# A change to a kernel

A Trainium2 kernel in raw Bass. Each change is traced through the code before it is run; then its result is given, and at the end why.

## The inputs

The reference program's inputs, by name, type and shape:

~~~text
x: float32 [4096, 256]
adj: float32 [4096, 4096]
L0_gnn_W1: float32 [256, 256]
L0_gnn_b1: float32 [256]
L0_gnn_asrc1: float32 [256]
L0_gnn_adst1: float32 [256]
L0_gnn_W2: float32 [256, 256]
L0_gnn_b2: float32 [256]
L0_gnn_asrc2: float32 [256]
L0_gnn_adst2: float32 [256]
L1_gnn_wq0: float32 [256, 256]
L1_gnn_bq0: float32 [256]
L1_gnn_wk0: float32 [256, 256]
L1_gnn_bk0: float32 [256]
L1_gnn_wv0: float32 [256, 256]
L1_gnn_bv0: float32 [256]
L1_gnn_wres: float32 [256, 256]
L1_gnn_bres: float32 [256]
L1_gnn_wq1: float32 [256, 256]
L1_gnn_bq1: float32 [256]
L1_gnn_wk1: float32 [256, 256]
L1_gnn_bk1: float32 [256]
L1_gnn_wv1: float32 [256, 256]
L1_gnn_bv1: float32 [256]
~~~

## The kernel

This version passes the check below. Parts that the changes do not touch are left out, as marked.

~~~python
import numpy as np
import concourse.bass as bass
from concourse import mybir
from contextlib import ExitStack
F32 = mybir.dt.float32
F32R = mybir.dt.float32r
BF16 = mybir.dt.bfloat16
ACT = mybir.ActivationFunctionType
ALU = mybir.AluOpType
AX = mybir.AxisListType
P = 128
N = 4096
D = 256
TILES = N // P
HALVES = D // P
CHUNK = 512
CHUNKS = N // CHUNK
BLOCKS = CHUNK // P
QUARTER = 1024
QUARTERS = N // QUARTER
CPQ = CHUNKS // QUARTERS
GROUP = 4
GROUPS = TILES // GROUP
SCALE = 1.0 / 16.0
SLOPE = 0.2
EPS = 1e-5
MASKED = -1e38
EXP_LAG = 2
GAT_LAG = 5
LOW_BY_PE = ((0, 1, 2, 4, 5, 6), (1, 2, 5, 6))
LAG = 3
class Signal:
    def __init__(self, sem, base):
        self.sem, self.base = sem, base
    def __call__(self, count):
        return self.sem, count + self.base
def due(count):
    return not isinstance(count, int) or count > 0
def steps(eng, body, first, steady, steady_end, last):
    for t in range(first, steady):
        body(t, t % 2)
    with eng.Fori(steady // 2, steady_end // 2) as u:
        body(2 * u, 0)
        body(2 * u + 1, 1)
    for t in range(steady_end, last):
        body(t, t % 2)
def exists(t):
    return not isinstance(t, int) or 0 <= t < TILES
def build(nc, x, adj, W1, b1, asrc1, adst1, W2, b2, asrc2, adst2,
          wq0, bq0, wk0, bk0, wv0, bv0, wres, bres, wq1, bq1, wk1, bk1, wv1, bv1, out):
    top = ExitStack()
    count = [0]
    def sem(name):
        count[0] += 1
        return top.enter_context(nc.semaphore(name))
    def scratch(name, shape, dt):
        return nc.dram_tensor(name, shape, dt, kind="Internal").ap()
    mask_dram = scratch("mask_scratch", (TILES, P, N), BF16)
# ... lines 59 to 63 left out
    with top:
        ident = top.enter_context(nc.sbuf_tensor("ident", [P, P], F32))
        ones = top.enter_context(nc.sbuf_tensor("ones", [P, P], F32))
        power = top.enter_context(nc.sbuf_tensor("power", [P, 1], F32))
        bank = [top.enter_context(nc.psum_tensor(f"bank{i}", [P, CHUNK], F32)) for i in range(8)]
        off_diag = top.enter_context(nc.sbuf_tensor("off_diag", [P, P], F32))
        neg_ident = top.enter_context(nc.sbuf_tensor("neg_ident", [P, P], F32R))
# ... lines 71 to 76 left out
        def sb(mem, name, shape, dt):
            return mem.enter_context(nc.sbuf_tensor(name, shape, dt))
        handles = {}
        def signal(name, a, total):
            if name not in handles:
                handles[name] = sem(name)
            return Signal(handles[name], a * total)
        def gat_layer(a):
            s = Space()
            with ExitStack() as kept:
                s.hv = sb(kept, f"g{a}_hv", [P, TILES, 2 * D], F32R)
                s.s_row = sb(kept, f"g{a}_s_row", [P, N], F32)
                s.d_col = sb(kept, f"g{a}_d_col", [P, TILES], F32)
                with ExitStack() as projection:
                    s.w_in = sb(projection, f"gp{a}_w_in", [P, HALVES, D], F32)
                    s.w_hi = sb(projection, f"gp{a}_w_hi", [P, HALVES, D], F32R)
                    s.w_lo = sb(projection, f"gp{a}_w_lo", [P, HALVES, D], F32R)
                    s.asrc = sb(projection, f"gp{a}_asrc", [P, D], F32)
                    s.adst = sb(projection, f"gp{a}_adst", [P, D], F32)
                    s.xin0 = sb(projection, f"gp{a}_xin0", [P, GROUP, D], F32)
                    s.xin1 = sb(projection, f"gp{a}_xin1", [P, GROUP, D], F32)
                    s.xt_hi = sb(projection, f"gp{a}_xt_hi", [P, HALVES, CHUNK], F32R)
                    s.xt_lo = sb(projection, f"gp{a}_xt_lo", [P, HALVES, CHUNK], F32R)
                    s.h = sb(projection, f"gp{a}_h", [P, GROUP, D], F32)
                    s.junk = sb(projection, f"gp{a}_junk", [P, D], F32)
                    s.s4 = sb(projection, f"gp{a}_s4", [P, GROUP], F32)
                    s.d4 = sb(projection, f"gp{a}_d4", [P, GROUP], F32)
                    s.diag = sb(projection, f"gp{a}_diag", [P, CHUNK], F32)
                with ExitStack() as main:
                    s.bias = sb(main, f"gm{a}_bias", [P, D], F32)
                    s.adj = sb(main, f"gm{a}_adj", [P, N], F32)
                    s.mask0 = sb(main, f"gm{a}_mask0", [P, N], BF16)
                    s.mask1 = sb(main, f"gm{a}_mask1", [P, N], BF16)
                    s.t0 = sb(main, f"gm{a}_t0", [P, N], F32)
                    s.t1 = sb(main, f"gm{a}_t1", [P, N], F32)
# ... lines 112 to 134 left out
            k.consts_in = signal("gp_consts_in", a, 3 * 16)
            k.x_in0 = signal("gp_x_in0", a, 8 * GROUPS)
            k.x_in1 = signal("gp_x_in1", a, 8 * GROUPS)
            k.w_hi_ready = signal("gp_w_hi_ready", a, 1)
            k.w_lo_ready = signal("gp_w_lo_ready", a, 1)
            k.xt_ready = signal("gp_xt_ready", a, HALVES * GROUPS)
            k.xt_hi_ready = signal("gp_xt_hi_ready", a, HALVES * GROUPS)
            k.xt_lo_ready = signal("gp_xt_lo_ready", a, HALVES * GROUPS)
            k.h_ready = signal("gp_h_ready", a, TILES)
            k.h_stored = signal("gp_h_stored", a, TILES)
            k.hv_hi_ready = signal("gp_hv_hi_ready", a, TILES)
            k.hv_lo_ready = signal("gp_hv_lo_ready", a, TILES)
            k.dots_ready = signal("gp_dots_ready", a, 2 * TILES)
            k.diag_ready = signal("gp_diag_ready", a, GROUPS)
            k.s_bcast_ready = signal("gp_s_bcast_ready", a, GROUPS)
            k.s_row_ready = signal("gp_s_row_ready", a, GROUPS)
            k.d_ready = signal("gp_d_ready", a, GROUPS)
            s.gm = k = Space()
            k.bias_in = signal("gm_bias_in", a, 16)
            k.adj_in0 = signal("gm_adj_in0", a, 16 * TILES)
# ... lines 155 to 294 left out
        att = [att_layer(a) for a in range(2)]
# ... lines 296 to 298 left out
        adj_quarters = adj.rearrange("(t p) (q n) -> t q p n", p=P, n=QUARTER)
        def node_tiles(t):
            return t.rearrange("(t p) d -> t p d", p=P)
        def node_groups(t):
            return t.rearrange("(g t p) d -> g p t d", p=P, t=GROUP)
        def on_all_partitions(v):
            return v.rearrange("(a d) -> a d", a=1).broadcast_to([P, v.shape[0]])
        def halves(w):
            return w.rearrange("(h p) d -> p h d", p=P)
        def behind(t, p, c, lag):
            return (t - 1, 1 - p, c - lag) if c >= lag else (t - 2, p, c - lag + CHUNKS)
        def apart(eng):
            eng.sem_inc(waits_passed, 1)
        def gp_over(eng, s, a):
            eng.wait_ge(*s.gp.h_ready(TILES))
            eng.wait_ge(*s.gp.hv_hi_ready(TILES))
            eng.wait_ge(*s.gp.hv_lo_ready(TILES))
            eng.wait_ge(*s.gp.s_row_ready(GROUPS))
            eng.wait_ge(*s.gp.d_ready(GROUPS))
            eng.wait_ge(*s.gp.s_bcast_ready(GROUPS))
        def gp_sync(sp, s, a):
            src, W, _, asrc, adst, _ = gat_args[a]
            sp.dma_start(s.w_in[:, :, :], halves(W)).then_inc(s.gp.consts_in.sem, 16)
            sp.dma_start(s.asrc[:, :], on_all_partitions(asrc)).then_inc(s.gp.consts_in.sem, 16)
            sp.dma_start(s.adst[:, :], on_all_partitions(adst)).then_inc(s.gp.consts_in.sem, 16)
            def load(g, p):
                if due(HALVES * (g - 1)):
                    sp.wait_ge(*s.gp.xt_ready(HALVES * (g - 1)))
                sp.dma_start([s.xin0, s.xin1][p][:, :, :], node_groups(src)[g]).then_inc([s.gp.x_in0, s.gp.x_in1][p].sem, 16)
            steps(sp, load, 0, 2, GROUPS, GROUPS)
        def gp_tensor(pe, s, a):
            pe.wait_ge(*s.gp.w_hi_ready(1))
            pe.wait_ge(*s.gp.w_lo_ready(1))
            def group(g, p):
                pe.wait_ge(*[s.gp.x_in0, s.gp.x_in1][p](8 * (g - p) + 16))
                if due(HALVES * (g - 1)):
                    pe.wait_ge(*s.gp.xt_hi_ready(HALVES * (g - 1)))
                if due(HALVES * (g - 1)):
                    pe.wait_ge(*s.gp.xt_lo_ready(HALVES * (g - 1)))
                xin = [s.xin0, s.xin1][p]
                for ch in range(HALVES):
                    for tt in range(GROUP):
                        last = nc.tensor.transpose(bank[2 * p + ch][:, tt * P:(tt + 1) * P],
                                                   xin[:, tt, ch * P:(ch + 1) * P], ident[:, :])
                    last.then_inc(s.gp.xt_ready.sem, 1)
                pe.wait_ge(*s.gp.xt_hi_ready(HALVES * (g + 1)))
                pe.wait_ge(*s.gp.xt_lo_ready(HALVES * (g + 1)))
                for tt in range(GROUP):
                    if due(GROUP * g + tt - 1):
                        pe.wait_ge(*s.gp.h_stored(GROUP * g + tt - 1))
                    o = bank[4 + tt % 2][:, 0:D]
                    c = slice(tt * P, (tt + 1) * P)
                    parts = [(x_, w_, ch) for ch in range(HALVES)
                             for x_, w_ in ((s.xt_hi, s.w_hi), (s.xt_hi, s.w_lo), (s.xt_lo, s.w_hi))]
                    for i, (x_, w_, ch) in enumerate(parts):
                        last = nc.tensor.matmul(o, x_[:, ch, c], w_[:, ch, :], start=i == 0, stop=i == len(parts) - 1)
                    last.then_inc(s.gp.h_ready.sem, 1)
                pe.wait_ge(*s.gp.diag_ready(g + 1))
                if due(g):
                    pe.wait_ge(*s.gp.s_row_ready(g))
                nc.tensor.matmul(bank[6][:, :], ones[:, :], s.diag[:, :], start=True, stop=True)\
                    .then_inc(s.gp.s_bcast_ready.sem, 1)
            steps(pe, group, 0, 2, GROUPS, GROUPS)
        def gp_scalar(act, s, a):
            act.wait_ge(*s.gp.consts_in(48))
            nc.scalar.activation(s.w_hi[:, :, :], s.w_in[:, :, :], ACT.Copy).then_inc(s.gp.w_hi_ready.sem, 1)
            def group(g, p):
                if due(GROUP * g):
                    act.wait_ge(*s.gp.h_ready(GROUP * g))
                for ch in range(HALVES):
                    act.wait_ge(*s.gp.xt_ready(HALVES * g + ch + 1))
                    nc.scalar.activation(s.xt_hi[:, ch, :], bank[2 * p + ch][:, :], ACT.Copy).then_inc(s.gp.xt_hi_ready.sem, 1)
                for tt in range(GROUP):
                    act.wait_ge(*s.gp.h_stored(GROUP * g + tt + 1))
                    apart(act)
                    nc.scalar.activation(s.hv[:, GROUP * g + tt, 0:D], s.h[:, tt, :], ACT.Copy)\
                        .then_inc(s.gp.hv_hi_ready.sem, 1)
                act.wait_ge(*s.gp.s_bcast_ready(g + 1))
                apart(act)
                nc.scalar.activation(s.s_row[:, bass.ds(g * CHUNK, CHUNK)], bank[6][:, :], ACT.Copy)\
                    .then_inc(s.gp.s_row_ready.sem, 1)
            steps(act, group, 0, 2, GROUPS, GROUPS)
        def gp_vector(dve, s, a):
            dve.wait_ge(*s.gp.w_hi_ready(1))
            nc.vector.tensor_tensor(s.w_lo[:, :, :], s.w_in[:, :, :], s.w_hi[:, :, :].bitcast(F32), ALU.subtract)\
                .then_inc(s.gp.w_lo_ready.sem, 1)
            def group(g, p):
                if due(GROUP * g):
                    dve.wait_ge(*s.gp.h_ready(GROUP * g))
                for ch in range(HALVES):
                    dve.wait_ge(*s.gp.xt_hi_ready(HALVES * g + ch + 1))
                    nc.vector.tensor_tensor(s.xt_lo[:, ch, :], bank[2 * p + ch][:, :],
                                            s.xt_hi[:, ch, :].bitcast(F32), ALU.subtract).then_inc(s.gp.xt_lo_ready.sem, 1)
                if due(GROUP * g):
                    dve.wait_ge(*s.gp.hv_hi_ready(GROUP * g))
                for tt in range(GROUP):
                    dve.wait_ge(*s.gp.h_ready(GROUP * g + tt + 1))
                    nc.vector.tensor_copy(s.h[:, tt, :], bank[4 + tt % 2][:, 0:D]).then_inc(s.gp.h_stored.sem, 1)
                for tt in range(GROUP):
                    dve.wait_ge(*s.gp.h_stored(GROUP * g + tt + 1))
                    if due(2 * (GROUP * g + tt)):
                        dve.wait_ge(*s.gp.dots_ready(2 * (GROUP * g + tt)))
                    nc.vector.tensor_tensor_reduce(out=s.junk[:, :], in0=s.h[:, tt, :], in1=s.asrc[:, :], scale=1.0,
                                                   scalar=0.0, op0=ALU.mult, op1=ALU.add,
                                                   accum_out=s.s4[:, tt:tt + 1]).then_inc(s.gp.dots_ready.sem, 1)
                    dve.wait_ge(*s.gp.dots_ready(2 * (GROUP * g + tt) + 1))
                    nc.vector.tensor_tensor_reduce(out=s.junk[:, :], in0=s.h[:, tt, :], in1=s.adst[:, :], scale=1.0,
                                                   scalar=0.0, op0=ALU.mult, op1=ALU.add,
                                                   accum_out=s.d4[:, tt:tt + 1]).then_inc(s.gp.dots_ready.sem, 1)
                if due(g):
                    dve.wait_ge(*s.gp.s_bcast_ready(g))
                dve.wait_ge(*s.gp.dots_ready(2 * GROUP * (g + 1)))
                for tt in range(GROUP):
                    last = nc.vector.tensor_scalar(s.diag[:, tt * P:(tt + 1) * P], ident[:, :], s.s4[:, tt:tt + 1],
                                                   None, ALU.mult)
                last.then_inc(s.gp.diag_ready.sem, 1)
                nc.vector.tensor_copy(s.d_col[:, bass.ds(g * GROUP, GROUP)], s.d4[:, :]).then_inc(s.gp.d_ready.sem, 1)
                for tt in range(GROUP):
                    dve.wait_ge(*s.gp.hv_hi_ready(GROUP * g + tt + 1))
                    nc.vector.tensor_tensor(s.hv[:, GROUP * g + tt, D:2 * D], s.h[:, tt, :],
                                            s.hv[:, GROUP * g + tt, 0:D].bitcast(F32), ALU.subtract)\
                        .then_inc(s.gp.hv_lo_ready.sem, 1)
            steps(dve, group, 0, 2, GROUPS, GROUPS)
        def gm_over(eng, s, a):
            eng.wait_ge(*s.gm.pv_done(TILES * CHUNKS))
            eng.wait_ge(*s.gm.hi_ready(TILES * CHUNKS))
            eng.wait_ge(*s.gm.lo_ready(TILES * (CHUNKS - len(LOW_BY_PE[a]))))
            eng.wait_ge(*s.gm.lo_act_ready(TILES * len(LOW_BY_PE[a])))
            eng.wait_ge(*s.gm.o_lo_ready(TILES))
            eng.wait_ge(*s.gm.y_ready(TILES))
            eng.wait_ge(*s.gm.y_stored0(8 * TILES))
            eng.wait_ge(*s.gm.y_stored1(8 * TILES))
            if a == 0:
                eng.wait_ge(*s.gm.mask_stored0(8 * TILES))
                eng.wait_ge(*s.gm.mask_stored1(8 * TILES))
        def low_count(a, t, c, by_pe):
            kind = [x for x in range(CHUNKS) if (x in LOW_BY_PE[a]) == by_pe]
            return len(kind) * t + len([x for x in kind if x <= c])
        def gm_sync(sp, s, a):
            src, _, bias, _, _, dst = gat_args[a]
            sp.dma_start(s.bias[:, :], on_all_partitions(bias)).then_inc(s.gm.bias_in.sem, 16)
            def tile(t, p):
                if exists(t + 1) and a == 0:
                    for q in range(QUARTERS):
                        if due(QUARTERS * t + q + 1):
                            sp.wait_ge(*s.gm.nb_ready(QUARTERS * t + q + 1))
                        sp.dma_start(s.adj[:, q * QUARTER:(q + 1) * QUARTER], adj_quarters[t + 1, q]).then_inc(
                            [s.gm.adj_in0, s.gm.adj_in1, s.gm.adj_in2, s.gm.adj_in3][q].sem, 16)
                if exists(t + 1) and a == 1:
                    if due(QUARTERS * t):
                        sp.wait_ge(*s.gm.t_ready(QUARTERS * t))
                        apart(sp)
                    sp.dma_start([s.mask1, s.mask0][p][:, :], mask_dram[t + 1]).then_inc(
                        [s.gm.mask_in1, s.gm.mask_in0][p].sem, 16)
                if exists(t) and a == 1:
# ... lines 454 to 457 left out
                if exists(t) and a == 0:
                    sp.wait_ge(*s.gm.mask_ready(t + 1))
                    apart(sp)
                    sp.dma_start(mask_dram[t], [s.mask0, s.mask1][p][:, :]).then_inc(
                        [s.gm.mask_stored0, s.gm.mask_stored1][p].sem, 16)
                if exists(t - 3):
                    sp.wait_ge(*s.gm.y_ready(t - 2))
                    sp.dma_start(node_tiles(dst)[t - 3], [s.y1, s.y0][p][:, :]).then_inc(
                        [s.gm.y_stored1, s.gm.y_stored0][p].sem, 16)
            steps(sp, tile, -1, 4, TILES - 2, TILES + 3)
        def gm_tensor(pe, s, a):
            def transposes(t, p, c):
                if c % CPQ == 0:
                    pe.wait_ge(*s.gm.p_ready(QUARTERS * t + c // CPQ + 1))
                by_pe = (c - 4) % CHUNKS in LOW_BY_PE[a]
                left = low_count(a, *((t, c - 4) if c >= 4 else (t - 1, c + 4)), by_pe)
                if due(left):
                    pe.wait_ge(*(s.gm.lo_act_ready if by_pe else s.gm.lo_ready)(left))
                for b in range(BLOCKS):
                    j = c * BLOCKS + b
                    last = nc.tensor.matmul(bank[c % 4][:, b * P:(b + 1) * P],
                                            [s.t0, s.t1][p][:, j * P:(j + 1) * P], ident[:, :], is_transpose=True,
                                            start=b == 0, stop=b == BLOCKS - 1)
                last.then_inc(s.gm.transposed.sem, 1)
            def subtract_high(t, c):
                pe.wait_ge(*s.gm.hi_ready(CHUNKS * t + c + 1))
                nc.tensor.matmul(bank[c % 4][:, :], neg_ident[:, :], s.pt_hi[c % 4][:, :], start=False, stop=True,
                                 skip_group_check=True).then_inc(s.gm.subtracted.sem, 1)
            def values(t, p, c):
                if c == 0:
# ... lines 488 to 510 left out
        def gm_scalar(act, s, a):
# ... lines 512 to 534 left out
            def output_low(t, p):
                act.wait_ge(*s.gm.pv_done(CHUNKS * (t + 1)))
                if due(t):
                    act.wait_ge(*s.gm.o_taken(t))
                nc.scalar.activation(s.o_lo[:, :], bank[4 + p][:, D:2 * D], ACT.Copy).then_inc(s.gm.o_lo_ready.sem, 1)
            def tile(t, p):
                for c in range(CHUNKS):
                    if c == 7 and exists(t - 2):
# ... lines 543 to 553 left out
                    if exists(before[0]) and before[2] in LOW_BY_PE[a]:
                        low(before[0], before[2])
            steps(act, tile, 1, 4, TILES, TILES + 2)
        def gm_vector(dve, s, a):
            def make_mask(t, p, q):
                col = slice(q * QUARTER, (q + 1) * QUARTER)
                dve.wait_ge(*[s.gm.adj_in0, s.gm.adj_in1, s.gm.adj_in2, s.gm.adj_in3][q](16 * (t + 1)))
                if q == 0 and due(8 * (t - p)):
                    dve.wait_ge(*[s.gm.mask_stored0, s.gm.mask_stored1][p](8 * (t - p)))
                nc.vector.tensor_scalar([s.mask0, s.mask1][p][:, col], s.adj[:, col], 0.0, MASKED, ALU.is_equal,
                                        ALU.mult).then_inc(s.gm.nb_ready.sem, 1)
            def join_self(t, p):
                dve.wait_ge(*s.gm.nb_ready(QUARTERS * (t + 1)))
                diagonal = [s.mask0, s.mask1][p][:, bass.ds(t * P, P)]
                nc.vector.tensor_tensor(diagonal, diagonal, off_diag[:, :], ALU.mult).then_inc(s.gm.mask_ready.sem, 1)
                dve.wait_ge(*s.gm.mask_ready(t + 1))
                apart(dve)
            def masked_scores(t, p, q):
                col = slice(q * QUARTER, (q + 1) * QUARTER)
                if due(CHUNKS * (t - 2) + CPQ * (q + 1)):
# ... lines 574 to 579 left out
            def row_constants(t, p):
                d = s.d_col[:, bass.ds(t, 1)]
                dve.wait_ge(*s.gm.t_ready(QUARTERS * (t + 1)))
                nc.vector.reduce_max(s.smax[:, :], s.max4[:, :], AX.X).then_inc(s.gm.smax_ready.sem, 1)
                dve.wait_ge(*s.gm.smax_ready(t + 1))
                apart(dve)
                nc.vector.tensor_scalar(s.zmax[:, :], s.smax[:, :], d, None, ALU.add).then_inc(s.gm.zmax_ready.sem, 1)
                dve.wait_ge(*s.gm.zmax_ready(t + 1))
                nc.vector.scalar_tensor_tensor(s.m[:, :], s.zmax[:, :], SLOPE, s.zmax[:, :], ALU.mult, ALU.max)\
# ... lines 589 to 608 left out
            def row_sum(t, p):
                dve.wait_ge(*s.gm.p_ready(QUARTERS * (t + 1)))
                nc.vector.reduce_sum(s.total[:, :], s.sum4[:, p, :], AX.X).then_inc(s.gm.sum_ready.sem, 1)
                dve.wait_ge(*s.gm.sum_ready(t + 1))
                nc.vector.reciprocal(s.rinv[:, p:p + 1], s.total[:, :]).then_inc(s.gm.rinv_ready.sem, 1)
            def finish(t, p):
# ... lines 615 to 627 left out
                else:
                    dve.wait_ge(*[s.gm.x_res_in0, s.gm.x_res_in1][p](8 * (t - p) + 16))
                    nc.vector.scalar_tensor_tensor(s.o[:, :], s.o[:, :], 0.0, [s.xres0, s.xres1][p][:, :],
                                                   ALU.max, ALU.add).then_inc(s.gm.residual_added.sem, 1)
                    dve.wait_ge(*s.gm.residual_added(t + 1))
                    statistics(dve, s, s.gm, t)
            def tile(t, p):
                for c in range(CHUNKS):
# ... lines 636 to 640 left out
                    if exists(t) and a == 1 and c == 0:
                        dve.wait_ge(*[s.gm.mask_in0, s.gm.mask_in1][p](8 * (t - p) + 16))
                        apart(dve)
                    if exists(t) and c % 2 == 0:
                        masked_scores(t, p, c // 2)
                    if exists(t) and c == CHUNKS - 2:
                        row_constants(t, p)
                    if exists(t + 1) and a == 0 and c % 2 == 1:
                        make_mask(t + 1, 1 - p, c // 2)
                    if exists(t + 1) and a == 0 and c == CHUNKS - 1:
                        join_self(t + 1, 1 - p)
                    if c == 3 and exists(t - 2):
                        row_sum(t - 2, p)
                    if c == 7 and exists(t - 2):
                        finish(t - 2, p)
                    if c == 1 and a == 1 and exists(t - 3):
                        normalize(dve, s, s.gm, [s.y1, s.y0][p], t - 3, 1 - p)
            dve.wait_ge(*s.gm.bias_in(16))
            steps(dve, tile, -1, 4, TILES - 2, TILES + 3)
        def gm_pool(pool, s):
            inverse_roots(pool, s, s.gm)
        def inverse_roots(pool, s, k):
            def tile(t, p):
                pool.wait_ge(*k.ve_ready(t + 1))
                nc.gpsimd.tensor_tensor(s.rstd[:, :], s.ve[:, :], power[:, :], ALU.pow).then_inc(k.rstd_ready.sem, 1)
            steps(pool, tile, 0, 2, TILES, TILES)
        def statistics(dve, s, k, t):
# ... lines 668 to 671 left out
            dve.wait_ge(*k.mean_ready(t + 1))
            nc.vector.tensor_scalar(s.ve[:, :], s.mv[:, 1:2], EPS, None, ALU.add).then_inc(k.ve_ready.sem, 1)
        def normalize(dve, s, k, y, t, p):
            dve.wait_ge(*k.rstd_ready(t + 1))
            if due(8 * (t - p)):
                dve.wait_ge(*[k.y_stored0, k.y_stored1][p](8 * (t - p)))
            nc.vector.tensor_scalar(y[:, :], s.o[:, :], s.mv[:, 0:1], s.rstd[:, :], ALU.subtract, ALU.mult)\
                .then_inc(k.y_ready.sem, 1)
# ... lines 680 to 697 left out
            def load(g, p):
                if due(HALVES * (g - 1)):
                    sp.wait_ge(*s.ap.xt_ready(HALVES * (g - 1)))
                sp.dma_start([s.xin0, s.xin1][p][:, :, :], node_groups(src)[g]).then_inc([s.ap.x_in0, s.ap.x_in1][p].sem, 16)
                if exists(g - 1):
                    store(g - 1)
# ... lines 704 to 769 left out
            def group(g, p):
                if due(GROUP * g):
                    act.wait_ge(*s.ap.vr_ready(GROUP * g))
                for ch in range(HALVES):
                    act.wait_ge(*s.ap.xt_ready(HALVES * g + ch + 1))
                    nc.scalar.activation(s.xt_hi[:, ch, :], bank[ch][:, :], ACT.Copy).then_inc(s.ap.xt_hi_ready.sem, 1)
                if due(16 * GROUP * g):
                    act.wait_ge(*s.ap.q_stored(16 * GROUP * g))
                for i in range(4):
                    act.wait_ge(*s.ap.qk_ready(4 * g + i + 1))
                    to = s.q_hl[:, 0, i, :] if i < 2 else s.kt_hi[:, i - 2, bass.ds(g * CHUNK, CHUNK)]
                    apart(act)
                    nc.scalar.activation(to, bank[2 + i][:, :], ACT.Identity, bias=s.bqk[:, i // 2, i % 2:i % 2 + 1],
                                         scale=1.0).then_inc(s.ap.qk_hi_ready.sem, 1)
                for tt in range(GROUP):
                    act.wait_ge(*s.ap.vr_biased(GROUP * g + tt + 1))
                    apart(act)
                    nc.scalar.activation(s.v[:, GROUP * g + tt, 0:D], s.vr[:, tt, 0:D], ACT.Copy)\
                        .then_inc(s.ap.v_hi_ready.sem, 1)
# ... lines 789 to 800 left out
            def group(g, p):
                if due(GROUP * g):
                    dve.wait_ge(*s.ap.vr_ready(GROUP * g))
                for ch in range(HALVES):
                    dve.wait_ge(*s.ap.xt_hi_ready(HALVES * g + ch + 1))
                    nc.vector.tensor_tensor(s.xt_lo[:, ch, :], bank[ch][:, :], s.xt_hi[:, ch, :].bitcast(F32),
                                            ALU.subtract).then_inc(s.ap.xt_lo_ready.sem, 1)
                if due(16 * GROUP * g):
                    dve.wait_ge(*s.ap.q_stored(16 * GROUP * g))
                for i in range(4):
                    dve.wait_ge(*s.ap.qk_hi_ready(4 * g + i + 1))
                    cols = bass.ds(g * CHUNK, CHUNK)
                    hi = s.q_hl[:, 0, i, :] if i < 2 else s.kt_hi[:, i - 2, cols]
                    lo = s.q_hl[:, 1, i, :] if i < 2 else s.kt_lo[:, i - 2, cols]
                    nc.vector.scalar_tensor_tensor(lo, bank[2 + i][:, :], s.bqk[:, i // 2, i % 2:i % 2 + 1],
                                                   hi.bitcast(F32), ALU.add, ALU.subtract).then_inc(s.ap.qk_lo_ready.sem, 1)
                if due(GROUP * g):
                    dve.wait_ge(*s.ap.v_hi_ready(GROUP * g))
                if a == 0:
                    if due(16 * g):
                        dve.wait_ge(*s.ap.res_stored(16 * g))
                for tt in range(GROUP):
                    dve.wait_ge(*s.ap.vr_ready(GROUP * g + tt + 1))
                    nc.vector.tensor_tensor(s.vr[:, tt, 0:nvr], bank[6 + tt % 2][:, 0:nvr], s.bvr[:, 0:nvr], ALU.add)\
                        .then_inc(s.ap.vr_biased.sem, 1)
                for tt in range(GROUP):
                    dve.wait_ge(*s.ap.v_hi_ready(GROUP * g + tt + 1))
                    nc.vector.tensor_tensor(s.v[:, GROUP * g + tt, D:2 * D], s.vr[:, tt, 0:D],
                                            s.v[:, GROUP * g + tt, 0:D].bitcast(F32), ALU.subtract)\
                        .then_inc(s.ap.v_lo_ready.sem, 1)
# ... lines 831 to 848 left out
            def load_adj(t, q):
                if due(QUARTERS * (t - 1) + q + 1):
                    sp.wait_ge(*s.am.att_ready(QUARTERS * (t - 1) + q + 1))
                sp.dma_start(s.adj[:, q * QUARTER:(q + 1) * QUARTER], adj_quarters[t, q]).then_inc(
                    [s.am.adj_in0, s.am.adj_in1, s.am.adj_in2, s.am.adj_in3][q].sem, 16)
# ... lines 854 to 892 left out
            def transposes(t, p, c):
                g = CHUNKS * t + c
                if c % CPQ == 0:
                    pe.wait_ge(*s.am.att_ready(QUARTERS * t + c // CPQ + 1))
                if due(g - 1):
                    pe.wait_ge(*s.am.hi_ready(g - 1))
                if due(g - 1):
                    pe.wait_ge(*s.am.lo_ready(g - 1))
                for b in range(BLOCKS):
                    j = c * BLOCKS + b
                    last = nc.tensor.transpose(bank[4 + c % 2][:, b * P:(b + 1) * P],
                                               [s.s0, s.s1][p][:, j * P:(j + 1) * P], ident[:, :])
                last.then_inc(s.am.transposed.sem, 1)
# ... lines 906 to 1097 left out
_INS = ['x', 'adj', 'L0_gnn_W1', 'L0_gnn_b1', 'L0_gnn_asrc1', 'L0_gnn_adst1', 'L0_gnn_W2', 'L0_gnn_b2',
# ... lines 1099 to 1101 left out
def kernel(**inputs):
# ... lines 1103 to 1106 left out
    for name in _INS:
        a = np.ascontiguousarray(inputs[name])
        arrays[f"in_{name}"] = a
        args.append(nc.dram_tensor(f"in_{name}", a.shape, mybir.dt.from_np(a.dtype), kind="ExternalInput").ap())
    out = nc.dram_tensor("out", (N, D), F32, kind="ExternalOutput").ap()
# ... lines 1112 to 1115 left out
~~~

## The check

Each version is built for the chip and then run in the instruction-level simulator with its race detector on. The run must end, and the outputs must be finite and agree with the reference within bounds. A version can fail by a data race, a semaphore race, a deadlock, NaN or inf, wrong values, a read of memory that it has not written, or a refusal by the build. The simulator fills memory that was never written with NaN and refuses most reads of bytes that still belong to an earlier tile. The race detector takes semaphore waits and drains, with what follows from them, as order. Queue order serves between TensorE's matmuls and transposes, except in the row-tile case below; on another engine it does not order a compute instruction's write after an earlier compute instruction's read, whatever the distance. It also counts as data races, when nothing orders them, two engines on one PSUM bank and 32-partition quadrant, reads included; two matmuls from different row tiles of one tiling mode into one bank and quadrant; and two Pool instructions in which different Q7 cores both read or both write the same 16 partitions, the cores being counted from each operand's start partition. A wait on an engine's compute instruction covers its earlier compute instructions. Most reads of SBUF or PSUM bytes last written under another tensor's name are refused, padding included.

## Change 1, to the kernel above

~~~diff
--- before.py
+++ after.py
@@ -46,6 +46,8 @@
         body(t, t % 2)
 def exists(t):
     return not isinstance(t, int) or 0 <= t < TILES
+def group_exists(g):
+    return not isinstance(g, int) or 0 <= g < GROUPS
 def build(nc, x, adj, W1, b1, asrc1, adst1, W2, b2, asrc2, adst2,
           wq0, bq0, wk0, bk0, wv0, bv0, wres, bres, wq1, bq1, wk1, bk1, wv1, bv1, out):
     top = ExitStack()
@@ -87,25 +89,24 @@
                 s.hv = sb(kept, f"g{a}_hv", [P, TILES, 2 * D], F32R)
                 s.s_row = sb(kept, f"g{a}_s_row", [P, N], F32)
                 s.d_col = sb(kept, f"g{a}_d_col", [P, TILES], F32)
+                s.adj = sb(kept, f"g{a}_adj", [P, N], F32)
+                s.mask0 = sb(kept, f"g{a}_mask0", [P, N], BF16)
                 with ExitStack() as projection:
-                    s.w_in = sb(projection, f"gp{a}_w_in", [P, HALVES, D], F32)
-                    s.w_hi = sb(projection, f"gp{a}_w_hi", [P, HALVES, D], F32R)
-                    s.w_lo = sb(projection, f"gp{a}_w_lo", [P, HALVES, D], F32R)
+                    s.w = sb(projection, f"gp{a}_w", [P, HALVES, D + 2], F32)
+                    s.w_hi = sb(projection, f"gp{a}_w_hi", [P, HALVES, D + 2], F32R)
+                    s.w_lo = sb(projection, f"gp{a}_w_lo", [P, HALVES, D + 2], F32R)
+                    s.ws = sb(projection, f"gp{a}_ws", [P, HALVES, P], F32)
+                    s.ws_hi = sb(projection, f"gp{a}_ws_hi", [P, HALVES, P], F32R)
+                    s.ws_lo = sb(projection, f"gp{a}_ws_lo", [P, HALVES, P], F32R)
                     s.asrc = sb(projection, f"gp{a}_asrc", [P, D], F32)
                     s.adst = sb(projection, f"gp{a}_adst", [P, D], F32)
+                    s.products = sb(projection, f"gp{a}_products", [P, HALVES, 2, D], F32)
                     s.xin0 = sb(projection, f"gp{a}_xin0", [P, GROUP, D], F32)
                     s.xin1 = sb(projection, f"gp{a}_xin1", [P, GROUP, D], F32)
-                    s.xt_hi = sb(projection, f"gp{a}_xt_hi", [P, HALVES, CHUNK], F32R)
-                    s.xt_lo = sb(projection, f"gp{a}_xt_lo", [P, HALVES, CHUNK], F32R)
-                    s.h = sb(projection, f"gp{a}_h", [P, GROUP, D], F32)
-                    s.junk = sb(projection, f"gp{a}_junk", [P, D], F32)
-                    s.s4 = sb(projection, f"gp{a}_s4", [P, GROUP], F32)
-                    s.d4 = sb(projection, f"gp{a}_d4", [P, GROUP], F32)
-                    s.diag = sb(projection, f"gp{a}_diag", [P, CHUNK], F32)
+                    s.xt_hi = sb(projection, f"gp{a}_xt_hi", [P, 2, HALVES, CHUNK], F32R)
+                    s.xt_lo = sb(projection, f"gp{a}_xt_lo", [P, 2, HALVES, CHUNK], F32R)
                 with ExitStack() as main:
                     s.bias = sb(main, f"gm{a}_bias", [P, D], F32)
-                    s.adj = sb(main, f"gm{a}_adj", [P, N], F32)
-                    s.mask0 = sb(main, f"gm{a}_mask0", [P, N], BF16)
                     s.mask1 = sb(main, f"gm{a}_mask1", [P, N], BF16)
                     s.t0 = sb(main, f"gm{a}_t0", [P, N], F32)
                     s.t1 = sb(main, f"gm{a}_t1", [P, N], F32)
@@ -135,20 +136,19 @@
             k.consts_in = signal("gp_consts_in", a, 3 * 16)
             k.x_in0 = signal("gp_x_in0", a, 8 * GROUPS)
             k.x_in1 = signal("gp_x_in1", a, 8 * GROUPS)
-            k.w_hi_ready = signal("gp_w_hi_ready", a, 1)
-            k.w_lo_ready = signal("gp_w_lo_ready", a, 1)
+            k.ws_columns_ready = signal("gp_ws_columns_ready", a, 2 * HALVES)
+            k.ws_ready = signal("gp_ws_ready", a, HALVES)
+            k.w_hi_ready = signal("gp_w_hi_ready", a, 2)
+            k.w_lo_ready = signal("gp_w_lo_ready", a, 2)
             k.xt_ready = signal("gp_xt_ready", a, HALVES * GROUPS)
             k.xt_hi_ready = signal("gp_xt_hi_ready", a, HALVES * GROUPS)
             k.xt_lo_ready = signal("gp_xt_lo_ready", a, HALVES * GROUPS)
             k.h_ready = signal("gp_h_ready", a, TILES)
-            k.h_stored = signal("gp_h_stored", a, TILES)
             k.hv_hi_ready = signal("gp_hv_hi_ready", a, TILES)
             k.hv_lo_ready = signal("gp_hv_lo_ready", a, TILES)
-            k.dots_ready = signal("gp_dots_ready", a, 2 * TILES)
-            k.diag_ready = signal("gp_diag_ready", a, GROUPS)
+            k.d_ready = signal("gp_d_ready", a, TILES)
             k.s_bcast_ready = signal("gp_s_bcast_ready", a, GROUPS)
             k.s_row_ready = signal("gp_s_row_ready", a, GROUPS)
-            k.d_ready = signal("gp_d_ready", a, GROUPS)
             s.gm = k = Space()
             k.bias_in = signal("gm_bias_in", a, 16)
             k.adj_in0 = signal("gm_adj_in0", a, 16 * TILES)
@@ -314,111 +314,131 @@
             eng.wait_ge(*s.gp.hv_hi_ready(TILES))
             eng.wait_ge(*s.gp.hv_lo_ready(TILES))
             eng.wait_ge(*s.gp.s_row_ready(GROUPS))
-            eng.wait_ge(*s.gp.d_ready(GROUPS))
+            eng.wait_ge(*s.gp.d_ready(TILES))
             eng.wait_ge(*s.gp.s_bcast_ready(GROUPS))
         def gp_sync(sp, s, a):
             src, W, _, asrc, adst, _ = gat_args[a]
-            sp.dma_start(s.w_in[:, :, :], halves(W)).then_inc(s.gp.consts_in.sem, 16)
+            sp.dma_start(s.w[:, :, 0:D], halves(W)).then_inc(s.gp.consts_in.sem, 16)
+            sp.dma_start(s.adst[:, :], on_all_partitions(adst)).then_inc(s.gp.consts_in.sem, 16)
             sp.dma_start(s.asrc[:, :], on_all_partitions(asrc)).then_inc(s.gp.consts_in.sem, 16)
-            sp.dma_start(s.adst[:, :], on_all_partitions(adst)).then_inc(s.gp.consts_in.sem, 16)
             def load(g, p):
                 if due(HALVES * (g - 1)):
                     sp.wait_ge(*s.gp.xt_ready(HALVES * (g - 1)))
                 sp.dma_start([s.xin0, s.xin1][p][:, :, :], node_groups(src)[g]).then_inc([s.gp.x_in0, s.gp.x_in1][p].sem, 16)
-            steps(sp, load, 0, 2, GROUPS, GROUPS)
+            load(0, 0)
+            load(1, 1)
+            load_first_mask(sp, s, a)
+            steps(sp, load, 2, 2, GROUPS, GROUPS)
         def gp_tensor(pe, s, a):
-            pe.wait_ge(*s.gp.w_hi_ready(1))
-            pe.wait_ge(*s.gp.w_lo_ready(1))
-            def group(g, p):
+            def transposes(g, p):
                 pe.wait_ge(*[s.gp.x_in0, s.gp.x_in1][p](8 * (g - p) + 16))
-                if due(HALVES * (g - 1)):
-                    pe.wait_ge(*s.gp.xt_hi_ready(HALVES * (g - 1)))
-                if due(HALVES * (g - 1)):
-                    pe.wait_ge(*s.gp.xt_lo_ready(HALVES * (g - 1)))
-                xin = [s.xin0, s.xin1][p]
+                if due(HALVES * g):
+                    pe.wait_ge(*s.gp.xt_hi_ready(HALVES * g))
+                    pe.wait_ge(*s.gp.xt_lo_ready(HALVES * g))
                 for ch in range(HALVES):
                     for tt in range(GROUP):
-                        last = nc.tensor.transpose(bank[2 * p + ch][:, tt * P:(tt + 1) * P],
-                                                   xin[:, tt, ch * P:(ch + 1) * P], ident[:, :])
+                        last = nc.tensor.transpose(bank[ch][:, tt * P:(tt + 1) * P],
+                                                   [s.xin0, s.xin1][p][:, tt, ch * P:(ch + 1) * P], ident[:, :])
                     last.then_inc(s.gp.xt_ready.sem, 1)
+            def products(g, p):
                 pe.wait_ge(*s.gp.xt_hi_ready(HALVES * (g + 1)))
                 pe.wait_ge(*s.gp.xt_lo_ready(HALVES * (g + 1)))
+                if due(g - 1):
+                    pe.wait_ge(*s.gp.s_row_ready(g - 1))
+                parts = [(w_, x_, ch) for ch in range(HALVES)
+                         for w_, x_ in ((s.ws_hi, s.xt_hi), (s.ws_hi, s.xt_lo), (s.ws_lo, s.xt_hi))]
+                for i, (w_, x_, ch) in enumerate(parts):
+                    last = nc.tensor.matmul(bank[6 + p][:, :], w_[:, ch, :], x_[:, p, ch, :], start=i == 0,
+                                            stop=i == len(parts) - 1)
+                last.then_inc(s.gp.s_bcast_ready.sem, 1)
                 for tt in range(GROUP):
-                    if due(GROUP * g + tt - 1):
-                        pe.wait_ge(*s.gp.h_stored(GROUP * g + tt - 1))
-                    o = bank[4 + tt % 2][:, 0:D]
+                    if due(GROUP * (g - 1) + tt + 1):
+                        pe.wait_ge(*s.gp.d_ready(GROUP * (g - 1) + tt + 1))
+                        pe.wait_ge(*s.gp.hv_lo_ready(GROUP * (g - 1) + tt + 1))
                     c = slice(tt * P, (tt + 1) * P)
                     parts = [(x_, w_, ch) for ch in range(HALVES)
                              for x_, w_ in ((s.xt_hi, s.w_hi), (s.xt_hi, s.w_lo), (s.xt_lo, s.w_hi))]
                     for i, (x_, w_, ch) in enumerate(parts):
-                        last = nc.tensor.matmul(o, x_[:, ch, c], w_[:, ch, :], start=i == 0, stop=i == len(parts) - 1)
+                        last = nc.tensor.matmul(bank[2 + tt][:, 0:D + 2], x_[:, p, ch, c], w_[:, ch, :], start=i == 0,
+                                                stop=i == len(parts) - 1)
                     last.then_inc(s.gp.h_ready.sem, 1)
-                pe.wait_ge(*s.gp.diag_ready(g + 1))
-                if due(g):
-                    pe.wait_ge(*s.gp.s_row_ready(g))
-                nc.tensor.matmul(bank[6][:, :], ones[:, :], s.diag[:, :], start=True, stop=True)\
-                    .then_inc(s.gp.s_bcast_ready.sem, 1)
-            steps(pe, group, 0, 2, GROUPS, GROUPS)
+            def group(g, p):
+                if group_exists(g + 1):
+                    transposes(g + 1, 1 - p)
+                if isinstance(g, int) and g == 0:
+                    pe.wait_ge(*s.gp.w_hi_ready(2))
+                    pe.wait_ge(*s.gp.w_lo_ready(2))
+                if group_exists(g):
+                    products(g, p)
+            steps(pe, group, -1, 2, GROUPS - 2, GROUPS)
         def gp_scalar(act, s, a):
-            act.wait_ge(*s.gp.consts_in(48))
-            nc.scalar.activation(s.w_hi[:, :, :], s.w_in[:, :, :], ACT.Copy).then_inc(s.gp.w_hi_ready.sem, 1)
-            def group(g, p):
-                if due(GROUP * g):
-                    act.wait_ge(*s.gp.h_ready(GROUP * g))
+            act.wait_ge(*s.gp.ws_columns_ready(2 * HALVES))
+            nc.scalar.activation(s.w_hi[:, :, :], s.w[:, :, :], ACT.Copy).then_inc(s.gp.w_hi_ready.sem, 1)
+            act.wait_ge(*s.gp.ws_ready(HALVES))
+            nc.scalar.activation(s.ws_hi[:, :, :], s.ws[:, :, :], ACT.Copy).then_inc(s.gp.w_hi_ready.sem, 1)
+            def features_high(g, p):
+                if due(GROUP * (g - 1)):
+                    act.wait_ge(*s.gp.h_ready(GROUP * (g - 1)))
                 for ch in range(HALVES):
                     act.wait_ge(*s.gp.xt_ready(HALVES * g + ch + 1))
-                    nc.scalar.activation(s.xt_hi[:, ch, :], bank[2 * p + ch][:, :], ACT.Copy).then_inc(s.gp.xt_hi_ready.sem, 1)
-                for tt in range(GROUP):
-                    act.wait_ge(*s.gp.h_stored(GROUP * g + tt + 1))
+                    nc.scalar.activation(s.xt_hi[:, p, ch, :], bank[ch][:, :], ACT.Copy).then_inc(s.gp.xt_hi_ready.sem, 1)
+            def group(g, p):
+                if group_exists(g + 1):
+                    features_high(g + 1, 1 - p)
+                if group_exists(g):
+                    act.wait_ge(*s.gp.s_bcast_ready(g + 1))
                     apart(act)
-                    nc.scalar.activation(s.hv[:, GROUP * g + tt, 0:D], s.h[:, tt, :], ACT.Copy)\
-                        .then_inc(s.gp.hv_hi_ready.sem, 1)
-                act.wait_ge(*s.gp.s_bcast_ready(g + 1))
-                apart(act)
-                nc.scalar.activation(s.s_row[:, bass.ds(g * CHUNK, CHUNK)], bank[6][:, :], ACT.Copy)\
-                    .then_inc(s.gp.s_row_ready.sem, 1)
-            steps(act, group, 0, 2, GROUPS, GROUPS)
+                    nc.scalar.activation(s.s_row[:, bass.ds(g * CHUNK, CHUNK)], bank[6 + p][:, :], ACT.Copy)\
+                        .then_inc(s.gp.s_row_ready.sem, 1)
+                    for tt in range(GROUP):
+                        act.wait_ge(*s.gp.h_ready(GROUP * g + tt + 1))
+                        apart(act)
+                        nc.scalar.activation(s.hv[:, GROUP * g + tt, 0:D], bank[2 + tt][:, 0:D], ACT.Copy)\
+                            .then_inc(s.gp.hv_hi_ready.sem, 1)
+            steps(act, group, -1, 2, GROUPS - 2, GROUPS)
         def gp_vector(dve, s, a):
+            dve.wait_ge(*s.gp.consts_in(48))
+            for i, att in enumerate((s.adst, s.asrc)):
+                for ch in range(HALVES):
+                    nc.vector.tensor_tensor_reduce(out=s.products[:, ch, i, :], in0=s.w[:, ch, 0:D], in1=att[:, :],
+                                                   scale=1.0, scalar=0.0, op0=ALU.mult, op1=ALU.add,
+                                                   accum_out=s.w[:, ch, D + i:D + i + 1])\
+                        .then_inc(s.gp.ws_columns_ready.sem, 1)
+            dve.wait_ge(*s.gp.ws_columns_ready(2 * HALVES))
+            for ch in range(HALVES):
+                nc.vector.tensor_scalar(s.ws[:, ch, :], ones[:, :], s.w[:, ch, D + 1:D + 2], None, ALU.mult)\
+                    .then_inc(s.gp.ws_ready.sem, 1)
             dve.wait_ge(*s.gp.w_hi_ready(1))
-            nc.vector.tensor_tensor(s.w_lo[:, :, :], s.w_in[:, :, :], s.w_hi[:, :, :].bitcast(F32), ALU.subtract)\
+            nc.vector.tensor_tensor(s.w_lo[:, :, :], s.w[:, :, :], s.w_hi[:, :, :].bitcast(F32), ALU.subtract)\
                 .then_inc(s.gp.w_lo_ready.sem, 1)
-            def group(g, p):
-                if due(GROUP * g):
-                    dve.wait_ge(*s.gp.h_ready(GROUP * g))
+            dve.wait_ge(*s.gp.ws_ready(HALVES))
+            dve.wait_ge(*s.gp.w_hi_ready(2))
+            nc.vector.tensor_tensor(s.ws_lo[:, :, :], s.ws[:, :, :], s.ws_hi[:, :, :].bitcast(F32), ALU.subtract)\
+                .then_inc(s.gp.w_lo_ready.sem, 1)
+            def features_low(g, p):
+                if due(GROUP * (g - 1)):
+                    dve.wait_ge(*s.gp.h_ready(GROUP * (g - 1)))
                 for ch in range(HALVES):
                     dve.wait_ge(*s.gp.xt_hi_ready(HALVES * g + ch + 1))
-                    nc.vector.tensor_tensor(s.xt_lo[:, ch, :], bank[2 * p + ch][:, :],
-                                            s.xt_hi[:, ch, :].bitcast(F32), ALU.subtract).then_inc(s.gp.xt_lo_ready.sem, 1)
-                if due(GROUP * g):
-                    dve.wait_ge(*s.gp.hv_hi_ready(GROUP * g))
-                for tt in range(GROUP):
-                    dve.wait_ge(*s.gp.h_ready(GROUP * g + tt + 1))
-                    nc.vector.tensor_copy(s.h[:, tt, :], bank[4 + tt % 2][:, 0:D]).then_inc(s.gp.h_stored.sem, 1)
-                for tt in range(GROUP):
-                    dve.wait_ge(*s.gp.h_stored(GROUP * g + tt + 1))
-                    if due(2 * (GROUP * g + tt)):
-                        dve.wait_ge(*s.gp.dots_ready(2 * (GROUP * g + tt)))
-                    nc.vector.tensor_tensor_reduce(out=s.junk[:, :], in0=s.h[:, tt, :], in1=s.asrc[:, :], scale=1.0,
-                                                   scalar=0.0, op0=ALU.mult, op1=ALU.add,
-                                                   accum_out=s.s4[:, tt:tt + 1]).then_inc(s.gp.dots_ready.sem, 1)
-                    dve.wait_ge(*s.gp.dots_ready(2 * (GROUP * g + tt) + 1))
-                    nc.vector.tensor_tensor_reduce(out=s.junk[:, :], in0=s.h[:, tt, :], in1=s.adst[:, :], scale=1.0,
-                                                   scalar=0.0, op0=ALU.mult, op1=ALU.add,
-                                                   accum_out=s.d4[:, tt:tt + 1]).then_inc(s.gp.dots_ready.sem, 1)
-                if due(g):
-                    dve.wait_ge(*s.gp.s_bcast_ready(g))
-                dve.wait_ge(*s.gp.dots_ready(2 * GROUP * (g + 1)))
-                for tt in range(GROUP):
-                    last = nc.vector.tensor_scalar(s.diag[:, tt * P:(tt + 1) * P], ident[:, :], s.s4[:, tt:tt + 1],
-                                                   None, ALU.mult)
-                last.then_inc(s.gp.diag_ready.sem, 1)
-                nc.vector.tensor_copy(s.d_col[:, bass.ds(g * GROUP, GROUP)], s.d4[:, :]).then_inc(s.gp.d_ready.sem, 1)
-                for tt in range(GROUP):
-                    dve.wait_ge(*s.gp.hv_hi_ready(GROUP * g + tt + 1))
-                    nc.vector.tensor_tensor(s.hv[:, GROUP * g + tt, D:2 * D], s.h[:, tt, :],
-                                            s.hv[:, GROUP * g + tt, 0:D].bitcast(F32), ALU.subtract)\
-                        .then_inc(s.gp.hv_lo_ready.sem, 1)
-            steps(dve, group, 0, 2, GROUPS, GROUPS)
+                    nc.vector.tensor_tensor(s.xt_lo[:, p, ch, :], bank[ch][:, :],
+                                            s.xt_hi[:, p, ch, :].bitcast(F32), ALU.subtract)\
+                        .then_inc(s.gp.xt_lo_ready.sem, 1)
+            def group(g, p):
+                if group_exists(g + 1):
+                    features_low(g + 1, 1 - p)
+                if group_exists(g):
+                    for tt in range(GROUP):
+                        dve.wait_ge(*s.gp.h_ready(GROUP * g + tt + 1))
+                        apart(dve)
+                        nc.vector.tensor_copy(s.d_col[:, bass.ds(GROUP * g + tt, 1)], bank[2 + tt][:, D:D + 1])\
+                            .then_inc(s.gp.d_ready.sem, 1)
+                        dve.wait_ge(*s.gp.hv_hi_ready(GROUP * g + tt + 1))
+                        nc.vector.tensor_tensor(s.hv[:, GROUP * g + tt, D:2 * D], bank[2 + tt][:, 0:D],
+                                                s.hv[:, GROUP * g + tt, 0:D].bitcast(F32), ALU.subtract)\
+                            .then_inc(s.gp.hv_lo_ready.sem, 1)
+                if isinstance(g, int) and g == 1:
+                    make_first_mask(dve, s, a)
+            steps(dve, group, -1, 2, GROUPS - 2, GROUPS)
         def gm_over(eng, s, a):
             eng.wait_ge(*s.gm.pv_done(TILES * CHUNKS))
             eng.wait_ge(*s.gm.hi_ready(TILES * CHUNKS))
@@ -434,16 +454,23 @@
         def low_count(a, t, c, by_pe):
             kind = [x for x in range(CHUNKS) if (x in LOW_BY_PE[a]) == by_pe]
             return len(kind) * t + len([x for x in kind if x <= c])
+        def load_first_mask(sp, s, a):
+            if a == 0:
+                load_adj(sp, s, 0)
+            else:
+                sp.dma_start(s.mask0[:, :], mask_dram[0]).then_inc(s.gm.mask_in0.sem, 16)
+        def load_adj(sp, s, t):
+            for q in range(QUARTERS):
+                if due(QUARTERS * (t - 1) + q + 1):
+                    sp.wait_ge(*s.gm.nb_ready(QUARTERS * (t - 1) + q + 1))
+                sp.dma_start(s.adj[:, q * QUARTER:(q + 1) * QUARTER], adj_quarters[t, q]).then_inc(
+                    [s.gm.adj_in0, s.gm.adj_in1, s.gm.adj_in2, s.gm.adj_in3][q].sem, 16)
         def gm_sync(sp, s, a):
             src, _, bias, _, _, dst = gat_args[a]
             sp.dma_start(s.bias[:, :], on_all_partitions(bias)).then_inc(s.gm.bias_in.sem, 16)
             def tile(t, p):
                 if exists(t + 1) and a == 0:
-                    for q in range(QUARTERS):
-                        if due(QUARTERS * t + q + 1):
-                            sp.wait_ge(*s.gm.nb_ready(QUARTERS * t + q + 1))
-                        sp.dma_start(s.adj[:, q * QUARTER:(q + 1) * QUARTER], adj_quarters[t + 1, q]).then_inc(
-                            [s.gm.adj_in0, s.gm.adj_in1, s.gm.adj_in2, s.gm.adj_in3][q].sem, 16)
+                    load_adj(sp, s, t + 1)
                 if exists(t + 1) and a == 1:
                     if due(QUARTERS * t):
                         sp.wait_ge(*s.gm.t_ready(QUARTERS * t))
@@ -464,7 +491,7 @@
                     sp.wait_ge(*s.gm.y_ready(t - 2))
                     sp.dma_start(node_tiles(dst)[t - 3], [s.y1, s.y0][p][:, :]).then_inc(
                         [s.gm.y_stored1, s.gm.y_stored0][p].sem, 16)
-            steps(sp, tile, -1, 4, TILES - 2, TILES + 3)
+            steps(sp, tile, 0, 4, TILES - 2, TILES + 3)
         def gm_tensor(pe, s, a):
             def transposes(t, p, c):
                 if c % CPQ == 0:
@@ -554,20 +581,25 @@
                     if exists(before[0]) and before[2] in LOW_BY_PE[a]:
                         low(before[0], before[2])
             steps(act, tile, 1, 4, TILES, TILES + 2)
+        def make_mask(dve, s, t, p, q):
+            col = slice(q * QUARTER, (q + 1) * QUARTER)
+            dve.wait_ge(*[s.gm.adj_in0, s.gm.adj_in1, s.gm.adj_in2, s.gm.adj_in3][q](16 * (t + 1)))
+            if q == 0 and due(8 * (t - p)):
+                dve.wait_ge(*[s.gm.mask_stored0, s.gm.mask_stored1][p](8 * (t - p)))
+            nc.vector.tensor_scalar([s.mask0, s.mask1][p][:, col], s.adj[:, col], 0.0, MASKED, ALU.is_equal,
+                                    ALU.mult).then_inc(s.gm.nb_ready.sem, 1)
+        def join_self(dve, s, t, p):
+            dve.wait_ge(*s.gm.nb_ready(QUARTERS * (t + 1)))
+            diagonal = [s.mask0, s.mask1][p][:, bass.ds(t * P, P)]
+            nc.vector.tensor_tensor(diagonal, diagonal, off_diag[:, :], ALU.mult).then_inc(s.gm.mask_ready.sem, 1)
+            dve.wait_ge(*s.gm.mask_ready(t + 1))
+            apart(dve)
+        def make_first_mask(dve, s, a):
+            if a == 0:
+                for q in range(QUARTERS):
+                    make_mask(dve, s, 0, 0, q)
+                join_self(dve, s, 0, 0)
         def gm_vector(dve, s, a):
-            def make_mask(t, p, q):
-                col = slice(q * QUARTER, (q + 1) * QUARTER)
-                dve.wait_ge(*[s.gm.adj_in0, s.gm.adj_in1, s.gm.adj_in2, s.gm.adj_in3][q](16 * (t + 1)))
-                if q == 0 and due(8 * (t - p)):
-                    dve.wait_ge(*[s.gm.mask_stored0, s.gm.mask_stored1][p](8 * (t - p)))
-                nc.vector.tensor_scalar([s.mask0, s.mask1][p][:, col], s.adj[:, col], 0.0, MASKED, ALU.is_equal,
-                                        ALU.mult).then_inc(s.gm.nb_ready.sem, 1)
-            def join_self(t, p):
-                dve.wait_ge(*s.gm.nb_ready(QUARTERS * (t + 1)))
-                diagonal = [s.mask0, s.mask1][p][:, bass.ds(t * P, P)]
-                nc.vector.tensor_tensor(diagonal, diagonal, off_diag[:, :], ALU.mult).then_inc(s.gm.mask_ready.sem, 1)
-                dve.wait_ge(*s.gm.mask_ready(t + 1))
-                apart(dve)
             def masked_scores(t, p, q):
                 col = slice(q * QUARTER, (q + 1) * QUARTER)
                 if due(CHUNKS * (t - 2) + CPQ * (q + 1)):
@@ -646,9 +678,9 @@
                     if exists(t) and c == CHUNKS - 2:
                         row_constants(t, p)
                     if exists(t + 1) and a == 0 and c % 2 == 1:
-                        make_mask(t + 1, 1 - p, c // 2)
+                        make_mask(dve, s, t + 1, 1 - p, c // 2)
                     if exists(t + 1) and a == 0 and c == CHUNKS - 1:
-                        join_self(t + 1, 1 - p)
+                        join_self(dve, s, t + 1, 1 - p)
                     if c == 3 and exists(t - 2):
                         row_sum(t - 2, p)
                     if c == 7 and exists(t - 2):
@@ -656,7 +688,7 @@
                     if c == 1 and a == 1 and exists(t - 3):
                         normalize(dve, s, s.gm, [s.y1, s.y0][p], t - 3, 1 - p)
             dve.wait_ge(*s.gm.bias_in(16))
-            steps(dve, tile, -1, 4, TILES - 2, TILES + 3)
+            steps(dve, tile, 0, 4, TILES - 2, TILES + 3)
         def gm_pool(pool, s):
             inverse_roots(pool, s, s.gm)
         def inverse_roots(pool, s, k):
~~~

### Trace

1. The diff, hunk by hunk.
- `group_exists(g)`: a helper that is true for a symbolic index or for 0..7.
- Allocation: `adj` and `mask0` move from `main` to `kept`; `w_in` becomes `w` with 258 columns; `w_hi`, `w_lo` also have 258; `ws`, `ws_hi`, `ws_lo`, `products` are new; `xt_hi`, `xt_lo` gain a parity dimension; `h`, `junk`, `s4`, `d4`, `diag` go.
- Signals: `ws_columns_ready` (4) and `ws_ready` (2) are added, `w_hi_ready` and `w_lo_ready` total 2, `d_ready` totals 32; `h_stored`, `dots_ready`, `diag_ready` go.
- `gp_over`: `d_ready(TILES)`.
- `gp_sync`: weights into `s.w[:, :, 0:D]`, loads 0 and 1, then the first mask's load, then loads 2..7.
- `gp_tensor`: transposes into banks 0 and 1, one group ahead; the broadcast product into bank 6 + p; projections into banks 2..5, 258 columns.
- `gp_scalar`: reads of banks 0/1, 6 + p, and 2 + tt.
- `gp_vector`: weight columns, low parts, reads of banks 0/1 and of 2 + tt (column D, then 0:D), and the first mask at g = 1.
- `gm`: loops begin at 0; `load_adj`, `make_mask`, `join_self` are lifted out.

2. Space. `kept` is 65,536 (hv) + 16,384 (s_row) + 128 + 16,384 (adj) + 8,192 (mask0) = 106,624 bytes per partition. `projection` adds 6,192 for the three w, 3,072 for the three ws, 2,048 for the vectors, 4,096 for products, 8,192 for xin and 16,384 for xt: 39,984. The sum is 146,608, far below about 208 KiB. `kept` plus `main` holds the same tensors as before.

3. Weight preparation. `consts_in(48)` covers all three loads. The DVE reduces write `s.w[:, ch, D + i]`, reading only `s.w[:, ch, 0:D]`, and `products[:, ch, i, :]` gives each its own output. i = 0 is `adst` into column 256, i = 1 is `asrc` into 257. `tensor_scalar` reads column D + 1 after `ws_columns_ready(2 * HALVES)`, 4 of 4. ACT reads all 258 columns after the same 4, so every byte of `w` has been written. `ws_hi` follows `ws_ready(2)`.
Can `w_hi_ready(1)` be met by the second increment? ACT is strict FIFO, so the first is always the `w_hi` instruction. `ws_lo` waits `w_hi_ready(2)`, and PE waits for both counts at 2 before `products(0)`. Closed.

4. Cycle between DVE and ACT in the preamble? DVE issues 4 reduces and 2 `ws` writes before its first wait on ACT; ACT waits only for those. No cycle.

5. Loop bounds. `steps(pe, group, -1, 2, 6, 8)`: t = -1 (p = 1), 0, 1; then Fori(1, 3) gives 2..5; then 6, 7. At -1 only `transposes(0, 0)` runs; at 7, `group_exists(8)` is false and `products(7, 1)` runs. `steps(sp, load, 2, 2, 8, 8)` gives 2..7. All groups are covered once.

6. Banks 0 and 1. `transposes(g)` waits `xt_hi_ready(2g)` and `xt_lo_ready(2g)`, so both readers of the previous group have finished. ACT reads bank ch after `xt_ready(2g + ch + 1)`, while PE may be on the other bank. DVE's subtraction waits `xt_hi_ready(2g + ch + 1)`, so it follows ACT on that bank. Ordered for g = 0, 3 and 7 alike.

7. Parity buffers of `xt`. `features_high(g)` rewrites parity p after `h_ready(4(g - 1))`. For g = 2 that is 4: all of `products(0)`, whose broadcast matmuls come earlier on PE. `products(0)` also waited `xt_lo_ready(2)`, so DVE's reading of `xt_hi[0]` is past. `features_low` has the same wait. Closed.

8. Banks 6 and 7. `products(g)` waits `s_row_ready(g - 1)`: for g = 2 that is 1, group 0's copy from bank 6. ACT reads bank 6 + p after `s_bcast_ready(g + 1)`, and DVE does not touch it in this phase. Closed.

9. Banks 2..5, first trip g = 0, tt = 0. PE's last matmul into bank 2 increments `h_ready` to 1. Two engines then depend on it.
DVE: `dve.wait_ge(*s.gp.h_ready(GROUP * g + tt + 1))`, then `tensor_copy(s.d_col[...], bank[2 + tt][:, D:D + 1])`.
ACT: `act.wait_ge(*s.gp.h_ready(GROUP * g + tt + 1))`, then `activation(s.hv[...], bank[2 + tt][:, 0:D], ACT.Copy)`.
Both read bank 2 on all 128 partitions, hence all four quadrants. Is the pair ordered by anything? ACT waits `s_bcast_ready(1)` and `h_ready(1)`, both from PE. No ACT wait in `gp_scalar` names `d_ready`. DVE's copy comes before its `hv_hi_ready(1)` wait, so it does not follow ACT's read.

10. Does `apart` order them? Its body is `eng.sem_inc(waits_passed, 1)`, an increment with no wait in the printed lines, so it holds neither engine back for the other. Does an indirect chain exist? DVE's earlier waits on ACT are `xt_hi_ready(4)` from `features_low(1)`, and ACT's `hv` read for tile 0 comes after that instruction on ACT; ACT's most recent dependence on DVE passes through PE and `xt_lo_ready`/`w_lo_ready`, both before the copy. Neither reaches the pair.
The columns differ (256 against 0..255), but the PSUM page of the Trainium skill says a different address in the same bank and quadrant still collides, and that a ScalarE read paired with a VectorE read does so too. The check counts reads as well. This is a fault.

11. Is the other DVE reader of that bank ordered? The `hv` low subtraction waits `hv_hi_ready(4g + tt + 1)`, so it follows ACT. PE's reuse of bank 2 + tt waits `d_ready` and `hv_lo_ready` of the previous group, and the latter implies ACT's read. Only the `d_col` copy is loose. It recurs each tile: for g = 3, tt = 2 both wait `h_ready(15)` and read bank 4; for the last, both wait `h_ready(32)` and read bank 5.

12. First mask. For a = 0, `load_adj(sp, s, 0)` gives counts -3..0, so no wait; four DMAs bring adj quarters, and `make_mask(dve, s, 0, 0, q)` waits 16 on each. `join_self` waits `nb_ready(4)`. The `gm` DVE loop starts at 0 and makes mask 1 onwards, so counts continue. For a = 1 `mask_in0` gets its first 16 from `load_first_mask`, and tile 0 loads `mask1` from `mask_dram[1]`. What orders layer 1's use of reused SBUF after earlier tensors lies partly in left-out lines (gat_layer, and the top-level sequence).

13. Operands. PSUM outputs are 258 × 4 = 1,032 bytes, inside a 2 KiB bank. All matmul operands are F32R tensors written as such. The one-column copy has a PSUM source and SBUF destination on VectorE, which is legal.

14. Weighing. The waits show no deadlock, and the values as traced are right: column D is h·adst and bank 6 + p holds the asrc sums on every partition. The unordered ACT and DVE reads of banks 2..5 are met in group 0 of the first layer, with no wait between them on any schedule. The forecast is a data race on a PSUM bank.

Verdict before the run: it fails with a data race (chance of passing: 4 in 100).

### Result

The version failed with a data race.

~~~text
PsumBankConflict: PSUM bank conflict (core 0): DVE READ(bank2) and the earlier Activation READ(bank2) both use PSUM bank 2, partitions 0-31, and nothing orders them: the earlier instruction is Activation instruction #9 and engine DVE is only synchronized with Activation instructions through #7.
Prior Instruction I-7004 : ACT Activation out=[dt.float32r@g0_hv_set:[[16384, 128], [1, 256]]] in=[dt.float32@bank2_set:[[512, 128], [1, 256]], 0, 1, 0] func=ActivationFunctionType.Copy  update:S[gp_hv_hi_ready]++1
Current Instruction I-9499 : DVE TensorCopy out=[dt.float32@g0_d_col_set:[[32, 128], [1, 1]]] in=[dt.float32@bank2_set+256:[[512, 128], [1, 1]]]  update:S[gp_d_ready]++1
~~~

## Trying a fix

Step 9 found this fault, and step 10 showed that no indirect chain orders the pair. DVE's `s.d_col` copy reads `bank2_set+256` while ACT instruction #9 reads columns 0 to 255; DVE is synchronized with ACT only through #7. The copy needs the `hv_hi_ready` wait that its subtraction already has.

~~~diff
--- before.py
+++ after.py
@@ -430,8 +430,8 @@
                     for tt in range(GROUP):
                         dve.wait_ge(*s.gp.h_ready(GROUP * g + tt + 1))
+                        dve.wait_ge(*s.gp.hv_hi_ready(GROUP * g + tt + 1))
                         apart(dve)
                         nc.vector.tensor_copy(s.d_col[:, bass.ds(GROUP * g + tt, 1)], bank[2 + tt][:, D:D + 1])\
                             .then_inc(s.gp.d_ready.sem, 1)
-                        dve.wait_ge(*s.gp.hv_hi_ready(GROUP * g + tt + 1))
                         nc.vector.tensor_tensor(s.hv[:, GROUP * g + tt, D:2 * D], bank[2 + tt][:, 0:D],
                                                 s.hv[:, GROUP * g + tt, 0:D].bitcast(F32), ALU.subtract)\
~~~

Both DVE reads of bank 2 + tt now follow ACT's read of it, and PE's rewrite still waits for `d_ready` and `hv_lo_ready`, so ACT cannot meet DVE there a group later. ACT's `hv` copy waits only for PE counts that do not depend on this tile's `d_ready`, so no cycle arises. Counts and space stay the same. The remaining risk is a second fault in the early mask load of layer 1 or in left-out lines. Chance of passing: 86 in 100.

The patched version passed the check.

The run confirms that the one moved wait orders both readers of banks 2 to 5 in the simulator; the patched version was not run on a chip. The patch cures the fault. It gives up the chance for the `d_col` copy to run before or beside ACT's read of the same bank, and leaving those two reads unordered was the fault. DVE's `h_ready` wait is now redundant but harmless, since `hv_hi_ready` implies it.

## Why change 1 failed

The rule that decides the case is that two engines may not use one PSUM bank and 32-partition quadrant without order between them, reads included and whatever the columns. It stands in the check's text and on the PSUM page of the Trainium skill.

A chip would be harmed too if the reads overlap: that page reports `PSUM_COLLISION` and mostly wrong data.

Before the change only DVE read the projection banks, into `s.h`, and ACT read `s.h`.

The trace in hindsight. The forecast of a data race was right, and steps 9 and 10 decided it; both hold. The numbers recount: 106,624 + 39,984 = 146,608 bytes; `h_ready` at 15 for g = 3, tt = 2 in bank 4, and at 32 for the last tile in bank 5. Step 12 left layer 1's reuse of SBUF partly to left-out lines. The patched version passed, so the check found no fault there, nor in the allocation, banks 0 and 1, the parity buffers or the early mask. The trace did not derive the numbers #9 and #7 of the message.

To carry over. When a change makes ACT and DVE both read a matmul's PSUM bank directly, check that waits, or what follows from them, order each ACT read against each DVE read of the same bank and 32-partition quadrant, in either direction. A wait of both engines for the matmul alone does not order the two reads, even where the columns are disjoint.
